# A change to a kernel

A Trainium2 kernel in Tile for eight cores. Each change is traced through the code before it is run; then its result is given, and at the end why.

## The inputs

From the reference program:

~~~python
kernel_name = 'mk_flamingo_gated_d1_seqx_r8_923132'
~~~

The reference program's inputs, by name, type and shape, before any split over the cores:

~~~text
x: bfloat16 [32, 64, 512]
ctx_4096: bfloat16 [32, 64, 512]
mask_1x1xSxS2_ff0: bfloat16 [1, 1, 64, 64]
g_xattn: bfloat16 [1]
g_ffn: bfloat16 [1]
L0_xattn_Wq: bfloat16 [4096, 512]
L0_xattn_Wk: bfloat16 [1024, 512]
L0_xattn_Wv: bfloat16 [1024, 512]
L0_xattn_Wo: bfloat16 [512, 4096]
L0_xattn_q_norm_w: bfloat16 [128]
L0_xattn_k_norm_w: bfloat16 [128]
L0_ffn_gate_w: bfloat16 [16, 512]
L0_ffn_w_gate_up: bfloat16 [16, 256, 512]
L0_ffn_w_down: bfloat16 [16, 512, 128]
L0_ffn_shared_w_gate_up: bfloat16 [1024, 512]
L0_ffn_shared_w_down: bfloat16 [512, 512]
~~~

## The kernel

This version passes the check below.

~~~python
from concourse import mybir
from concourse.masks import make_identity
import concourse.bass as bass
from concourse.libnrt import ArmIdentity
from concourse.kernels.custom_comms.operand import get_peer_info
BF = mybir.dt.bfloat16
F32 = mybir.dt.float32
FH = mybir.dt.float16
ALU = mybir.AluOpType
ACT = mybir.ActivationFunctionType
AX = mybir.AxisListType
PSUM = bass.MemoryType.PSUM
def input_shard_spec():
    C = ("core_a", "core_b", "hbm")
    return {
        "x": (C, None, None),
        "ctx_4096": (C, None, None),
        "L0_xattn_Wq": (C, None),
        "L0_xattn_Wv": (C, None),
        "L0_xattn_Wo": (None, C),
        "L0_ffn_w_gate_up": (C, None, None),
        "L0_ffn_w_down": (C, None, None),
        "L0_ffn_shared_w_gate_up": (C, None),
        "L0_ffn_shared_w_down": (C, None),
    }
def kernel(tc, ins, outs):
    nc = tc.nc
    out = outs[0]
    x, ctx = ins["x"], ins["ctx_4096"]
    Wq, Wk, Wv, Wo = (ins["L0_xattn_" + n] for n in ("Wq", "Wk", "Wv", "Wo"))
    GU, DN = ins["L0_ffn_w_gate_up"], ins["L0_ffn_w_down"]
    SGU, SD, GW = ins["L0_ffn_shared_w_gate_up"], ins["L0_ffn_shared_w_down"], ins["L0_ffn_gate_w"]
    mask = ins["mask_1x1xSxS2_ff0"]
    groups = [list(range(8))]
    NG = 8
    with (
        tc.sbuf_pool(name="per", bufs=1) as per,
        tc.sbuf_pool(name="wk", bufs=2) as wk,
        tc.tile_pool(name="psA", bufs=2, space=PSUM) as psA,
        tc.tile_pool(name="psB", bufs=1, space=PSUM) as psB,
    ):
        early_cm = tc.sbuf_pool(name="early", bufs=1)
        early = early_cm.__enter__()
        ctx_n = early.tile([128, 2, 512], BF, name="ctx_n")
        x_n = per.tile([128, 2, 512], BF, name="x_n")
        wq_n = early.tile([128, 4, 512], BF, name="wq_n")
        wk_n = early.tile([128, 8, 512], BF, name="wk_n")
        wv_n = early.tile([128, 512], BF, name="wv_n")
        wo_n = early.tile([128, 4, 512], BF, name="wo_n")
        gu_n = early.tile([128, 4, 512], BF, name="gu_n")
        dn_n = early.tile([128, 2, 4, 128], BF, name="dn_n")
        sgu_n = early.tile([128, 512], BF, name="sgu_n")
        sd_n = early.tile([64, 512], BF, name="sd_n")
        gw_n = early.tile([16, 512], BF, name="gw_n")
        maskt = per.tile([128, 64], BF, name="maskt")
        nw = per.tile([128, 2], BF, name="nw")
        gts = per.tile([128, 2], BF, name="gts")
        ctx_r = ctx[:, :, :].rearrange("(t b) s d -> (b s) t d", b=2)
        x_r = x[:, :, :].rearrange("(t b) s d -> (b s) t d", b=2)
        wk_r = Wk[:, :].rearrange("(a p) f -> p a f", p=128)
        nc.sync.dma_start(out=wq_n[:], in_=Wq[:, :].rearrange("(a p) f -> p a f", p=128))
        nc.scalar.dma_start(out=ctx_n[:], in_=ctx_r)
        nc.sync.dma_start(out=wk_n[:, 0:4, :], in_=wk_r[:, 0:4, :])
        nc.scalar.dma_start(out=x_n[:], in_=x_r)
        nc.sync.dma_start(out=wk_n[:, 4:8, :], in_=wk_r[:, 4:8, :])
        nc.sync.dma_start(out=wv_n[:], in_=Wv[:, :])
        ET = mybir.EngineType
        order_cm = tc.manual_schedule(engines={ET.PE, ET.Activation, ET.DVE, ET.Pool})
        order_cm.__enter__()
        ident = per.tile([128, 128], BF, name="ident")
        make_identity(nc, ident[:])
        ones1 = per.tile([128, 1], BF, name="ones1")
        nc.vector.memset(ones1[:], 1.0)
        mhalf = per.tile([128, 8], F32, name="mhalf")
        nc.vector.memset(mhalf[:], -0.5)
        identh = per.tile([128, 128], FH, name="identh")
        nc.vector.tensor_copy(out=identh[:], in_=ident[:])
        sel = per.tile([16, 16, 128], FH, name="sel")
        nc.vector.tensor_copy(out=sel[:], in_=ident[0:16, 0:16].unsqueeze(2).broadcast_to([16, 16, 128]))
        iota = per.tile([128, 16], F32, name="iota")
        nc.gpsimd.iota(iota[:], [[1, 16]], base=0, channel_multiplier=0, allow_small_or_imprecise_dtypes=True)
        ptz = [per.tile([128, 2, 4, 128], FH, name=f"ptz{i}") for i in range(2)]
        rot = [0]
        inatt = []
        def big(shape, dt, name):
            if inatt:
                return psB.tile(shape, dt, name=name, tag="op", bufs=2)
            rot[0] = (rot[0] + 1) % 6
            if rot[0] < 2:
                return psA.tile(shape, dt, name=name, tag="big")
            if rot[0] < 4:
                return psB.tile(shape, dt, name=name, tag="op", bufs=2)
            return psB.tile(shape, dt, name=name, tag=("sp", "pt")[rot[0] - 4])
        def evac(out_ap, in_ap, eng):
            if eng == "v":
                return nc.vector.tensor_copy(out=out_ap, in_=in_ap)
            return nc.scalar.copy(out=out_ap, in_=in_ap)
        def tr4(dst, src, eng, dt=BF, rows=128):
            ps = big([128, 4, rows], dt, "ps_tr")
            for kb in range(4):
                nc.tensor.transpose(ps[:, kb, :], src[:, kb * 128:(kb + 1) * 128], (ident if dt == BF else identh)[0:rows, 0:rows])
            return evac(dst, ps[:], eng)
        def tr8(T, col, srcs, eng, dt=BF):
            ps = big([128, 2, 4, 128], dt, "ps_tr")
            for a in range(2):
                for kb in range(4):
                    nc.tensor.transpose(ps[:, a, kb, :], srcs[a][:, kb * 128:(kb + 1) * 128], (ident if dt == BF else identh)[:])
            return evac(T[:, :, col:col + 256].rearrange("p k (a f) -> p a k f", f=128), ps[:], eng)
        wq_t = [early.tile([128, 4, 256], BF, name=f"wq_t{h}") for h in range(2)]
        wo_t = [early.tile([128, 2, 512], BF, name=f"wo_t{h}") for h in range(2)]
        wv_t = early.tile([128, 4, 128], BF, name="wv_t")
        gu_t = per.tile([128, 4, 512], BF, name="gu_t")
        m_t = per.tile([128, 1792], BF, name="m_t")
        wq_all = [per.tile([128, 8, 4, 256], BF, name=f"wq_all{h}") for h in range(2)]
        wo_all = [per.tile([128, 8, 2, 512], BF, name=f"wo_all{h}") for h in range(2)]
        wkT = early.tile([128, 4, 1024], BF, name="wkT")
        wvT = early.tile([128, 8, 4, 128], BF, name="wvT")
        ctxT = early.tile([128, 4, 256], BF, name="ctxT")
        xT = per.tile([128, 4, 256], FH, name="xT")
        gT = per.tile([128, 4, 16], BF, name="gT")
        def gather(cc, dst, src, sem):
            return cc.remote_dma_broadcast_einops(dst, src, remote_sem=sem, repeat="R p f -> S p R f")
        def prep_wq(h):
            for a in range(2):
                g = tr4(wq_t[h][:, :, a * 128:(a + 1) * 128], wq_n[:, 2 * h + a, :], "vs"[a])
            return g
        def prep_wo(h):
            for j in range(2):
                ps = big([128, 4, 128], BF, "ps_wo")
                for a in range(4):
                    nc.tensor.transpose(ps[:, a, :], wo_n[:, a, (2 * h + j) * 128:(2 * h + j + 1) * 128], ident[:])
                evac(wo_t[h][:, j, :], ps[:].rearrange("p a f -> p (a f)"), "vs"[j])
        def after(load, dep):
            tc.add_manual_dep(load.ins, dep.ins.name, mybir.DependencyInfo(mybir.DependencyClass.Sync, mybir.DependencyReason.DATA), reason="dma queue order")
        cc_cm = tc.collective(replica_groups=groups, shared_outs=[wq_all[0][:], wq_all[1][:], wo_all[0][:], wo_all[1][:], wvT[:]], sems=5)
        cc = cc_cm.__enter__()
        def send(i, dst, src):
            inc = gather(cc, dst, src, cc.sems[i])
            cc.wait_inc(cc.sems[i], inc, acquire=[dst])
        def send_wq(h):
            send((0, 2)[h], wq_all[h][:].rearrange("p r k f -> p r (k f)"), wq_t[h][:].rearrange("p k f -> p (k f)"))
        def send_wo(h):
            send(3 + h, wo_all[h][:].rearrange("p r h f -> p r (h f)"), wo_t[h][:].rearrange("p h f -> p (h f)"))
        prep_wq(0)
        send_wq(0)
        gate0 = prep_wq(1)
        d = nc.sync.dma_start(out=wo_n[:], in_=Wo[:, :].rearrange("(a p) f -> p a f", p=128))
        after(d, gate0)
        mask2 = mask[:, :, :, :].rearrange("a b q k -> (a b q) k")
        for h in range(2):
            d = nc.sync.dma_start(out=maskt[h * 64:h * 64 + 64, :], in_=mask2)
            after(d, gate0)
        for i in range(2):
            nc.gpsimd.memset(ptz[i][:], 0.0)
        def ln_stats(src):
            st = wk.tile([128, 6], F32, name="st")
            mv = wk.tile([128, 2], F32, name="mv")
            rs = wk.tile([128, 1], F32, name="rs")
            nc.vector.bn_stats(out=st[:], in_=src)
            nc.vector.bn_aggr(out=mv[:], in_=st[:])
            nc.vector.tensor_scalar(out=rs[:], in0=mv[:, 1:2], scalar1=1e-5, scalar2=None, op0=ALU.add)
            nc.gpsimd.tensor_tensor(out=rs[:], in0=rs[:], in1=mhalf[:, 0:1], op=ALU.pow)
            return mv, rs
        def ln_apply(src, dst, mvrs, lo=None):
            mv, rs = mvrs
            nc.vector.tensor_scalar(out=dst, in0=src, scalar1=mv[:, 0:1], scalar2=rs[:], op0=ALU.subtract, op1=ALU.mult)
            if lo is not None:
                f = wk.tile([128, 512], F32, name="lnf")
                nc.vector.tensor_scalar(out=f[:], in0=src, scalar1=mv[:, 0:1], scalar2=rs[:], op0=ALU.subtract, op1=ALU.mult)
                nc.gpsimd.tensor_tensor(out=lo, in0=f[:], in1=dst, op=ALU.subtract)
        xh = per.tile([128, 2, 512], FH, name="xh")
        wqk = per.tile([128, 1], F32, name="wqk")
        kT = per.tile([128, 8, 256], FH, name="kT")
        v_sb = per.tile([128, 2, 1024], FH, name="v_sb")
        kh = early.tile([128, 2, 1024], FH, name="kh")
        ksq = early.tile([128, 512], F32, name="ksq")
        kss = early.tile([128, 2, 8], F32, name="kss")
        kps = {}
        def k_mm(half, t):
            hs = slice(half * 512, half * 512 + 512)
            kp = psB.tile([128, 512], F32, name="kp", tag=f"acc{t}")
            for kb in range(4):
                nc.tensor.matmul(kp[:], ctxT[:, kb, t * 128:(t + 1) * 128], wkT[:, kb, hs], start=kb == 0, stop=kb == 3)
            kps[half, t] = kp
        def k_sq(half, t):
            kp = kps[half, t]
            for g in range(4):
                nc.scalar.activation(out=ksq[:, g * 128:(g + 1) * 128], in_=kp[:, g * 128:(g + 1) * 128], func=ACT.Square, accum_out=kss[:, t, half * 4 + g:half * 4 + g + 1])
            gs = slice(half * 4, half * 4 + 4)
            nc.vector.tensor_scalar(out=kss[:, t, gs], in0=kss[:, t, gs], scalar1=1.0 / 128, scalar2=1e-5, op0=ALU.mult, op1=ALU.add)
            nc.gpsimd.tensor_tensor(out=kss[:, t, gs], in0=kss[:, t, gs], in1=mhalf[:, 0:4], op=ALU.pow)
        def k_norm(half, t):
            hs = slice(half * 512, half * 512 + 512)
            gs = slice(half * 4, half * 4 + 4)
            return nc.vector.tensor_tensor(
                out=kh[:, t, hs].rearrange("p (g f) -> p g f", f=128),
                in0=kps[half, t][:].rearrange("p (g f) -> p g f", f=128),
                in1=kss[:, t, gs].unsqueeze(2).broadcast_to([128, 4, 128]), op=ALU.mult)
        def k_tr(half, t, name="ps_k"):
            gs = slice(half * 4, half * 4 + 4)
            ps = big([128, 4, 128], FH, name)
            for g in range(4):
                nc.tensor.transpose(ps[:, g, :], kh[:, t, (half * 4 + g) * 128:(half * 4 + g + 1) * 128], identh[:])
            nc.vector.tensor_scalar(out=kT[:, gs, t * 128:(t + 1) * 128], in0=ps[:], scalar1=wqk[:], scalar2=None, op0=ALU.mult)
        tr8(ctxT, 0, [ctx_n[:, 0, :], ctx_n[:, 1, :]], "v")
        tr8(wkT, 0, [wk_n[:, 0, :], wk_n[:, 1, :]], "s")
        tr8(wkT, 256, [wk_n[:, 2, :], wk_n[:, 3, :]], "v")
        mvrs = [ln_stats(x_n[:, t, :]) for t in range(2)]
        k_mm(0, 0)
        k_sq(0, 0)
        k_mm(0, 1)
        for t in range(2):
            ln_apply(x_n[:, t, :], xh[:, t, :], mvrs[t])
        tr8(wkT, 512, [wk_n[:, 4, :], wk_n[:, 5, :]], "v")
        k_sq(0, 1)
        gate1 = k_norm(0, 0)
        tr4(wv_t[:], wv_n[:], "s")
        send(1, wvT[:].rearrange("p r k f -> p r (k f)"), wv_t[:].rearrange("p k f -> p (k f)"))
        send_wq(1)
        with nc.allow_non_contiguous_dma(reason="tiny"):
            for d in (
                nc.sync.dma_start(out=nw[:, 0:1], in_=ins["L0_xattn_q_norm_w"][:].unsqueeze(1)),
                nc.sync.dma_start(out=nw[:, 1:2], in_=ins["L0_xattn_k_norm_w"][:].unsqueeze(1)),
                nc.sync.dma_start(out=gts[:, 0:1], in_=ins["g_xattn"][:].unsqueeze(0).broadcast_to([128, 1])),
                nc.sync.dma_start(out=gts[:, 1:2], in_=ins["g_ffn"][:].unsqueeze(0).broadcast_to([128, 1])),
            ):
                after(d, gate0)
        tr8(xT, 0, [xh[:, 0, :], xh[:, 1, :]], "v", dt=FH)
        tr8(wkT, 768, [wk_n[:, 6, :], wk_n[:, 7, :]], "s")
        k_mm(1, 0)
        gate2 = k_norm(0, 1)
        for d in (
            nc.sync.dma_start(out=gu_n[:], in_=GU[:, :, :].rearrange("e (a p) f -> p (e a) f", p=128)),
            nc.sync.dma_start(out=dn_n[:], in_=DN[:, :, :].rearrange("e (a p) f -> p e a f", p=128)),
            nc.sync.dma_start(out=sgu_n[:], in_=SGU[:, :]),
            nc.sync.dma_start(out=sd_n[:], in_=SD[:, :]),
            nc.sync.dma_start(out=gw_n[:], in_=GW[:, :]),
        ):
            after(d, gate2)
        nc.vector.tensor_tensor(out=wqk[:], in0=nw[:, 0:1], in1=nw[:, 1:2], op=ALU.mult)
        k_tr(0, 0)
        k_tr(0, 1)
        k_sq(1, 0)
        k_mm(1, 1)
        k_sq(1, 1)
        k_norm(1, 0)
        k_norm(1, 1)
        def prep_ffn(part):
            if part == 0:
                for a in range(2):
                    tr8(gu_t, a * 256, [gu_n[:, 2 * a, :], gu_n[:, 2 * a + 1, :]], "vs"[a])
                return
            tr4(m_t[:, 0:512].rearrange("p (k f) -> p k f", k=4), sgu_n[:], "v")
            tr4(m_t[:, 512:768].rearrange("p (k f) -> p k f", k=4), sd_n[:], "s", rows=64)
            ps = big([128, 8, 128], BF, "ps_dn")
            for e in range(2):
                for a in range(4):
                    nc.tensor.transpose(ps[:, e * 4 + a, :], dn_n[:, e, a, :], ident[:])
            evac(m_t[:, 768:1792].rearrange("p (a f) -> p a f", a=8), ps[:], "v")
            tr4(gT[:], gw_n[:], "s", rows=16)
        def v_proj(half):
            for t in range(2):
                hs = slice(half * 512, half * 512 + 512)
                vp = psB.tile([128, 512], F32, name="vp", tag="op", bufs=2)
                for kb in range(4):
                    nc.tensor.matmul(vp[:].rearrange("p (r f) -> p r f", r=4), ctxT[:, kb, t * 128:(t + 1) * 128], wvT[:, half * 4:half * 4 + 4, kb, :], start=kb == 0, stop=kb == 3)
                evac(v_sb[:, t, hs], vp[:], "vs"[t])
        oT = per.tile([128, 32, 256], FH, name="oT")
        acc = [psB.tile([128, 512], F32, name=f"at{t}", tag=f"acc{t}") for t in range(2)]
        st_ = [dict() for _ in range(NG)]
        def hi(i):
            return i // 4, 2 * (i % 4)
        def q_mm(i, hp):
            half, s0 = hi(i)
            qp = psA.tile([128, 2, 256], F32, name="qp", tag="big")
            for j in range(2):
                for kb in range(4):
                    nc.tensor.matmul(qp[:, j, :], wq_all[half][:, s0 + hp, kb, j * 128:(j + 1) * 128], xT[:, kb, :], start=kb == 0, stop=kb == 3)
            st_[i]["qp", hp] = qp
        def q_ev(i, hp):
            d = st_[i]
            if hp == 0:
                d["q"] = wk.tile([128, 4, 4, 64], FH, name="q_sb")
                d["q2"] = wk.tile([128, 4, 4, 64], BF, name="q2")
            qv = d["qp", hp][:].rearrange("p j (b s) -> p j b s", s=64)
            qo = d["q"][:, :, hp * 2:hp * 2 + 2, :].rearrange("p b j s -> p j b s")
            (nc.vector.tensor_copy if hp else nc.scalar.copy)(out=qo, in_=qv)
        def q_sq(i, hp):
            d = st_[i]
            nc.scalar.activation(out=d["q2"][:, :, hp * 2:hp * 2 + 2, :], in_=d["q"][:, :, hp * 2:hp * 2 + 2, :], func=ACT.Square)
        def s_mm(i):
            d = st_[i]
            _, s0 = hi(i)
            d["ssq"] = ssq = psB.tile([128, 8], F32, name="ssq", tag="pt")
            d["sp"] = sp = psB.tile([128, 8, 64], F32, name="sp", tag="sp")
            for hp in range(2):
                for b in range(4):
                    n = hp * 4 + b
                    nc.tensor.matmul(ssq[:, n:n + 1], d["q2"][:, b, hp * 2:hp * 2 + 2, :].rearrange("p j s -> p (j s)"), ones1[:], start=True, stop=True)
            for hp in range(2):
                for b in range(4):
                    n = hp * 4 + b
                    nc.tensor.matmul(sp[:, n, :], d["q"][:, b, hp * 2:hp * 2 + 2, :].rearrange("p j s -> p (j s)"), kT[:, s0 + hp, b * 64:(b + 1) * 64], start=True, stop=True)
        def c_rq(i):
            d = st_[i]
            d["rq"] = rq = wk.tile([128, 8], F32, name="rq")
            nc.vector.tensor_scalar(out=rq[:], in0=d["ssq"][:], scalar1=128e-5, scalar2=None, op0=ALU.add)
            nc.gpsimd.tensor_tensor(out=rq[:], in0=rq[:], in1=mhalf[:], op=ALU.pow)
        def c_t1(i):
            d = st_[i]
            d["t1"] = t1 = wk.tile([128, 8, 64], F32, name="t1")
            nc.vector.tensor_tensor(out=t1[:], in0=d["sp"][:], in1=d["rq"][:].unsqueeze(2).broadcast_to([128, 8, 64]), op=ALU.mult)
            nc.gpsimd.tensor_tensor(out=t1[:], in0=t1[:], in1=maskt[:].unsqueeze(1).broadcast_to([128, 8, 64]), op=ALU.add)
        def c_max(i):
            d = st_[i]
            d["nm"] = nm = wk.tile([128, 8], F32, name="nm")
            nc.vector.tensor_reduce(out=nm[:], in_=d["t1"][:], axis=AX.X, op=ALU.max)
        def c_sub(i):
            d = st_[i]
            t1 = d["t1"]
            nc.gpsimd.tensor_tensor(out=t1[:], in0=t1[:], in1=d["nm"][:].unsqueeze(2).broadcast_to([128, 8, 64]), op=ALU.subtract)
        def c_exp(i):
            d = st_[i]
            d["ex"] = ex = wk.tile([128, 8, 64], FH, name="ex")
            nc.scalar.activation(out=ex[:], in_=d["t1"][:], func=ACT.Exp)
        def c_pr(i):
            d = st_[i]
            ex = d["ex"]
            sm = wk.tile([128, 8], F32, name="sm")
            nc.vector.tensor_reduce(out=sm[:], in_=ex[:], axis=AX.X, op=ALU.add)
            nc.vector.reciprocal(out=sm[:], in_=sm[:])
            d["sm"] = sm
        def c_pr2(i):
            d = st_[i]
            ex, sm = d["ex"], d["sm"]
            d["pr"] = pr = wk.tile([128, 2, 4, 64], FH, name="pr")
            nc.vector.tensor_tensor(out=pr[:].rearrange("p h b k -> p (h b) k"), in0=ex[:], in1=sm[:].unsqueeze(2).broadcast_to([128, 8, 64]), op=ALU.mult)
        def pt_mm(i):
            d = st_[i]
            pt = psB.tile([128, 2, 2, 128], FH, name="pt", tag="pt")
            for t in range(2):
                for hp in range(2):
                    nc.tensor.transpose(pt[:, t, hp, :], d["pr"][:, hp, 2 * t:2 * t + 2, :].rearrange("p b k -> p (b k)"), identh[:])
            z = ptz[i % 2]
            for half in range(2):
                pp = slice(half * 64, half * 64 + 64)
                nc.scalar.copy(
                    out=z[pp, :, :, pp],
                    in_=pt[pp].rearrange("p t hp (j s) -> p t (hp j) s", s=64))
        def pv_mm(i):
            _, s0 = hi(i)
            z = ptz[i % 2]
            for t in range(2):
                op_ = psB.tile([128, 4, 128], F32, name="op_", tag="op", bufs=2)
                for hp in range(2):
                    nc.tensor.matmul(op_[:, 2 * hp:2 * hp + 2, :], v_sb[:, t, (s0 + hp) * 128:(s0 + hp + 1) * 128], z[:, t, 2 * hp:2 * hp + 2, :], start=True, stop=True)
                st_[i]["op", t] = op_
        def o_ev(i):
            for t in range(2):
                nc.scalar.copy(out=oT[:, i * 4:i * 4 + 4, t * 128:(t + 1) * 128], in_=st_[i]["op", t][:])
        def o_mm(t, i):
            half, s0 = hi(i)
            for j in range(4):
                hd = i * 4 + j
                nc.tensor.matmul(acc[t][:], oT[:, hd, t * 128:(t + 1) * 128], wo_all[half][:, s0 + j // 2, j % 2, :], start=hd == 0, stop=hd == 31)
        late_ = {}
        def open_ffn():
            cc_cm.__exit__(None, None, None)
            early_cm.__exit__(None, None, None)
            late_["cm"] = tc.tile_pool(name="late", bufs=1, reuse_waits="tile")
            late_["p"] = late_["cm"].__enter__()
            late_["gu"] = gu_all = late_["p"].tile([128, 8, 4, 512], BF, name="gu_all")
            late_["m"] = m_all = late_["p"].tile([128, 8, 1792], BF, name="m_all")
            with tc.collective(replica_groups=groups, shared_outs=[gu_all[:], m_all[:]], sems=2, stream="ffn") as c2:
                inc2 = gather(c2, gu_all[:].rearrange("p r k f -> p r (k f)"), gu_t[:].rearrange("p k f -> p (k f)"), c2.sems[0])
                inc3 = gather(c2, m_all[:], m_t[:], c2.sems[1])
                c2.wait_inc(c2.sems[0], inc2, acquire=[gu_all[:]])
                c2.wait_inc(c2.sems[1], inc3, acquire=[m_all[:]])
        fill = {4: [(0, 0)], 5: [(0, 1)], 6: [(0, 2)], 7: [(0, 3)], 8: [(1, 0), (1, 1), (0, 4), (1, 2)], 9: [(1, 3), (0, 5)], 10: [(1, 4), (0, 6)], 11: [(0, 7), (1, 5), (1, 6), (1, 7)]}
        inatt.append(1)
        tg = per.tile([128, 2], F32, name="tg")
        for i in range(NG + 4):
            j1, j2, j3, j4 = i - 1, i - 2, i - 3, i - 4
            has = lambda j: 0 <= j < NG
            if has(j2):
                c_max(j2)
            if has(i):
                q_mm(i, 0)
                q_ev(i, 0)
                q_sq(i, 0)
            if has(j4):
                pv_mm(j4)
            if has(j3):
                c_pr(j3)
            if i == 1:
                k_tr(1, 0)
                k_tr(1, 1)
            if has(j1):
                s_mm(j1)
                c_rq(j1)
            if has(j2):
                c_sub(j2)
            if has(j3):
                c_pr2(j3)
            if has(i):
                q_mm(i, 1)
                q_ev(i, 1)
            if has(j1):
                c_t1(j1)
            if has(j4):
                o_ev(j4)
            if has(j3):
                pt_mm(j3)
            if has(i):
                q_sq(i, 1)
            if has(j2):
                c_exp(j2)
            if i == 1:
                prep_wo(0)
                prep_wo(1)
                send_wo(0)
                send_wo(1)
            if i == 1:
                v_proj(0)
            if i == 2:
                v_proj(1)
                prep_ffn(0)
                prep_ffn(1)
            if i == 3:
                nc.scalar.activation(out=tg[:], in_=gts[:], func=ACT.Tanh)
                open_ffn()
            for c in fill.get(i, ()):
                o_mm(*c)
        order_cm.__exit__(None, None, None)
        late, late_cm, gu_all, m_all = late_["p"], late_["cm"], late_["gu"], late_["m"]
        at = acc
        inatt.clear()
        x1 = late.tile([128, 2, 512], F32, name="x1")
        x2h = late.tile([128, 2, 512], FH, name="x2h")
        x2T = late.tile([128, 4, 256], FH, name="x2T")
        x2l = late.tile([128, 2, 512], FH, name="x2l")
        x2lT = late.tile([128, 4, 256], FH, name="x2lT")
        cT = late.tile([16, 256], FH, name="cT")
        for t in range(2):
            nc.vector.scalar_tensor_tensor(out=x1[:, t, :], in0=at[t][:], scalar=tg[:, 0:1], in1=x_n[:, t, :], op0=ALU.mult, op1=ALU.add)
            ln_apply(x1[:, t, :], x2h[:, t, :], ln_stats(x1[:, t, :]), x2l[:, t, :])
            ps = big([128, 4, 128], FH, "ps_x2")
            for kb in range(4):
                nc.tensor.transpose(ps[:, kb, :], x2h[:, t, kb * 128:(kb + 1) * 128], identh[:])
            evac(x2T[:, :, t * 128:(t + 1) * 128], ps[:], "s")
        for t in range(2):
            ps = big([128, 4, 128], FH, "ps_x2")
            for kb in range(4):
                nc.tensor.transpose(ps[:, kb, :], x2l[:, t, kb * 128:(kb + 1) * 128], identh[:])
            evac(x2lT[:, :, t * 128:(t + 1) * 128], ps[:], "v")
            lp = psB.tile([128, 16], F32, name="lp", tag="pt")
            for part in range(2):
                for kb in range(4):
                    nc.tensor.matmul(lp[:], (x2T, x2lT)[part][:, kb, t * 128:(t + 1) * 128], gT[:, kb, :], start=part + kb == 0, stop=part + kb == 4)
            lg = wk.tile([128, 16], F32, name="lg")
            nc.vector.tensor_copy(out=lg[:], in_=lp[:])
            mx = wk.tile([128, 8], F32, name="mx")
            ix = wk.tile([128, 8], mybir.dt.uint32, name="ix")
            ixf = wk.tile([128, 2], F32, name="ixf")
            nc.vector.max(out=mx[:], in_=lg[:])
            nc.vector.max_index(out=ix[:], in_max=mx[:], in_values=lg[:])
            nc.vector.tensor_copy(out=ixf[:], in_=ix[:, 0:2])
            dd = wk.tile([128, 1], F32, name="dd")
            nc.vector.tensor_tensor(out=dd[:], in0=mx[:, 0:1], in1=mx[:, 1:2], op=ALU.subtract)
            nc.scalar.activation(out=dd[:], in_=dd[:], func=ACT.Tanh, scale=0.5)
            w12 = wk.tile([128, 2], F32, name="w12")
            nc.vector.tensor_scalar(out=w12[:, 0:1], in0=dd[:], scalar1=0.5, scalar2=0.5, op0=ALU.mult, op1=ALU.add)
            nc.vector.tensor_scalar(out=w12[:, 1:2], in0=dd[:], scalar1=-0.5, scalar2=0.5, op0=ALU.mult, op1=ALU.add)
            c1 = wk.tile([128, 16], F32, name="c1")
            c2 = wk.tile([128, 16], F32, name="c2")
            cb = wk.tile([128, 16], FH, name="cb")
            nc.vector.tensor_scalar(out=c1[:], in0=iota[:], scalar1=ixf[:, 0:1], scalar2=w12[:, 0:1], op0=ALU.is_equal, op1=ALU.mult)
            nc.vector.tensor_scalar(out=c2[:], in0=iota[:], scalar1=ixf[:, 1:2], scalar2=w12[:, 1:2], op0=ALU.is_equal, op1=ALU.mult)
            nc.vector.tensor_tensor(out=cb[:], in0=c1[:], in1=c2[:], op=ALU.add)
            cp = psB.tile([16, 128], FH, name="cp", tag="pt")
            nc.tensor.transpose(cp[:], cb[:], identh[:])
            nc.vector.tensor_copy(out=cT[:, t * 128:(t + 1) * 128], in_=cp[:])
        yp = [psB.tile([128, 512], F32, name="yp0", tag="acc0")]
        wq_flat = [w[:].rearrange("p r k f -> p (r k f)") for w in wq_all]
        acts = wq_flat[1][:, 0:5120].rearrange("p (i t) -> p i t", t=256)
        for i in range(20):
            gp = big([128, 2, 256], F32, "gp")
            for j in range(2):
                for kb in range(4):
                    if i < 4:
                        w = m_all[:, j * 4 + i, kb * 128:(kb + 1) * 128]
                    else:
                        r, el = (i - 4) // 2, (i - 4) % 2
                        o = el * 256 + j * 128
                        w = gu_all[:, r, kb, o:o + 128]
                    nc.tensor.matmul(gp[:, j, :], w, x2T[:, kb, :], start=kb == 0, stop=kb == 3)
            sg = wk.tile([128, 256], BF, name="sg")
            nc.scalar.activation(out=sg[:], in_=gp[:, 0, :], func=ACT.Silu)
            if i < 4:
                nc.vector.tensor_tensor(out=acts[:, i, :], in0=gp[:, 1, :], in1=sg[:], op=ALU.mult)
            else:
                e = i - 4
                if e % 2 == 0:
                    cbp = big([128, 2, 256], F32, "cbp")
                    for ee in range(2):
                        nc.tensor.matmul(cbp[:, ee, :], sel[:, e + ee, :], cT[:], start=True, stop=True)
                tm = wk.tile([128, 256], BF, name="tm")
                nc.vector.tensor_tensor(out=tm[:], in0=gp[:, 1, :], in1=sg[:], op=ALU.mult)
                nc.vector.tensor_tensor(out=acts[:, i, :], in0=cbp[:, e % 2, :], in1=tm[:], op=ALU.mult)
        y_bf = wq_flat[1][:, 5120:6144].rearrange("p (t f) -> p t f", t=2)
        y_all = [wq_flat[0][:, 0:4096].rearrange("p (r f) -> p r f", r=8)] + [wq_flat[0][:, 4096 + h * 2048:6144 + h * 2048].rearrange("p (r f) -> p r f", r=8) for h in range(2)]
        out_r = out[:, :, :].rearrange("(r t b) s d -> t (b s) r d", t=2, b=2)
        def down(ps, t, c0, cn):
            for i in range(20):
                if i < 4:
                    r0, rn = c0 // 64, cn // 64
                    w = m_all[:, r0:r0 + rn, 512 + i * 64:512 + (i + 1) * 64]
                    o = ps.rearrange("p (r f) -> p r f", r=rn)
                else:
                    r, el = (i - 4) // 2, (i - 4) % 2
                    w = m_all[:, r, 768 + el * 512 + c0:768 + el * 512 + c0 + cn]
                    o = ps
                nc.tensor.matmul(o, acts[:, i, t * 128:(t + 1) * 128], w, start=i == 0, stop=i == 19)
        at_logical = {a.logical: a.pa for a in (ArmIdentity(k, n=128) for k in range(128))}
        def ship(cc, n, t, c0, cn):
            src = y_bf[:, t, c0:c0 + cn]
            for arm in tc.SwitchCoreId([ET.Pool], n=128):
                rank = arm.logical % 8
                base = arm.logical - rank
                root = at_logical[base]
                if rank:
                    peer = get_peer_info(arm.pa, root)
                    cc.remote_dma(y_all[n][:, rank, :], src, remote_sem=cc.sems[n], pid=root.pnc, routing_id=root.rid, dma_engine_mask=peer.peer_dma_mask)
                else:
                    if n == 0:
                        cc.wait_entry_barrier(synchronizes=[y_all[n]])
                    total = sum(get_peer_info(at_logical[base + r], root).peer_dma_mask.bit_count() for r in range(1, 8))
                    cc.wait_inc(cc.sems[n], total, acquire=[y_all[n]])
            nc.scalar.dma_start(out=out_r[t][:, 0, c0:c0 + cn], in_=src)
            nc.sync.dma_start(out=out_r[t][:, 1:8, c0:c0 + cn], in_=y_all[n][:, 1:8, :])
        with tc.collective(replica_groups=groups, shared_outs=y_all, sems=3, stream="out") as cc:
            down(yp[0][:], 0, 0, 512)
            nc.vector.scalar_tensor_tensor(out=y_bf[:, 0, :], in0=yp[0][:], scalar=tg[:, 1:2], in1=x1[:, 0, :], op0=ALU.mult, op1=ALU.add)
            ship(cc, 0, 0, 0, 512)
            for h in range(2):
                yh = psB.tile([128, 256], F32, name="yh", tag=("acc1", "acc0")[h])
                down(yh[:], 1, h * 256, 256)
                nc.vector.scalar_tensor_tensor(out=y_bf[:, 1, h * 256:h * 256 + 256], in0=yh[:], scalar=tg[:, 1:2], in1=x1[:, 1, h * 256:h * 256 + 256], op0=ALU.mult, op1=ALU.add)
                ship(cc, 1 + h, 1, h * 256, 256)
        late_cm.__exit__(None, None, None)
~~~

## The check

Each version is built for the chip and then run in the instruction-level simulator with its race detector on. The run must end, and the outputs must be finite and agree with the reference within bounds. A version can fail by a data race, a semaphore race, a deadlock, NaN or inf, wrong values, a read of memory that it has not written, or a refusal by the build. The simulator fills memory that was never written with NaN and refuses most reads of bytes that still belong to an earlier tile. Tile gives a tile its slot at its first write; tiles of one tag take their slots in the order in which the code first writes them, while other ready work may be reordered; a deadlock over slots is found when the kernel is built. The race detector takes semaphore waits and drains, with what follows from them, as order. Queue order serves between TensorE's matmuls and transposes, except in the row-tile case below; on another engine it does not order a compute instruction's write after an earlier compute instruction's read, whatever the distance. It also counts as data races, when nothing orders them, two engines on one PSUM bank and 32-partition quadrant, reads included; two matmuls from different row tiles of one tiling mode into one bank and quadrant; and two Pool instructions in which different Q7 cores both read or both write the same 16 partitions, the cores being counted from each operand's start partition. A wait on an engine's compute instruction covers its earlier compute instructions. Most reads of SBUF or PSUM bytes last written under another tensor's name are refused, padding included.

## Change 1, to the kernel above

~~~diff
--- before.py
+++ after.py
@@ -227,7 +227,6 @@
                 after(d, gate0)
         tr8(xT, 0, [xh[:, 0, :], xh[:, 1, :]], "v", dt=FH)
         tr8(wkT, 768, [wk_n[:, 6, :], wk_n[:, 7, :]], "s")
-        k_mm(1, 0)
         gate2 = k_norm(0, 1)
         for d in (
             nc.sync.dma_start(out=gu_n[:], in_=GU[:, :, :].rearrange("e (a p) f -> p (e a) f", p=128)),
@@ -240,11 +239,6 @@
         nc.vector.tensor_tensor(out=wqk[:], in0=nw[:, 0:1], in1=nw[:, 1:2], op=ALU.mult)
         k_tr(0, 0)
         k_tr(0, 1)
-        k_sq(1, 0)
-        k_mm(1, 1)
-        k_sq(1, 1)
-        k_norm(1, 0)
-        k_norm(1, 1)
         def prep_ffn(part):
             if part == 0:
                 for a in range(2):
@@ -376,45 +370,56 @@
                 inc3 = gather(c2, m_all[:], m_t[:], c2.sems[1])
                 c2.wait_inc(c2.sems[0], inc2, acquire=[gu_all[:]])
                 c2.wait_inc(c2.sems[1], inc3, acquire=[m_all[:]])
-        fill = {4: [(0, 0)], 5: [(0, 1)], 6: [(0, 2)], 7: [(0, 3)], 8: [(1, 0), (1, 1), (0, 4), (1, 2)], 9: [(1, 3), (0, 5)], 10: [(1, 4), (0, 6)], 11: [(0, 7), (1, 5), (1, 6), (1, 7)]}
+        fill_a = {8: [(0, 4), (1, 2)], 9: [(1, 4), (0, 5)], 10: []}
+        fill_b = {4: [(0, 0)], 5: [(0, 1)], 6: [(0, 2)], 7: [(0, 3)], 8: [(1, 3)], 9: [(0, 6)], 10: [(0, 7), (1, 5), (1, 6), (1, 7)]}
         inatt.append(1)
         tg = per.tile([128, 2], F32, name="tg")
-        for i in range(NG + 4):
-            j1, j2, j3, j4 = i - 1, i - 2, i - 3, i - 4
+        for i in range(NG + 3):
+            j1, j2, j3 = i - 1, i - 2, i - 3
             has = lambda j: 0 <= j < NG
-            if has(j2):
-                c_max(j2)
+            if has(j3):
+                c_pr(j3)
+                c_pr2(j3)
             if has(i):
                 q_mm(i, 0)
                 q_ev(i, 0)
                 q_sq(i, 0)
-            if has(j4):
-                pv_mm(j4)
-            if has(j3):
-                c_pr(j3)
+            if i == 0:
+                k_mm(1, 0)
+                k_sq(1, 0)
             if i == 1:
                 k_tr(1, 0)
                 k_tr(1, 1)
             if has(j1):
-                s_mm(j1)
+                if i < NG:
+                    s_mm(j1)
                 c_rq(j1)
             if has(j2):
+                c_max(j2)
                 c_sub(j2)
             if has(j3):
-                c_pr2(j3)
+                pt_mm(j3)
+            if has(j2):
+                c_exp(j2)
             if has(i):
                 q_mm(i, 1)
                 q_ev(i, 1)
             if has(j1):
                 c_t1(j1)
-            if has(j4):
-                o_ev(j4)
+            if i == 0:
+                k_norm(1, 0)
+                k_mm(1, 1)
+                k_sq(1, 1)
+            for c in fill_a.get(i, ()):
+                o_mm(*c)
             if has(j3):
-                pt_mm(j3)
+                pv_mm(j3)
             if has(i):
                 q_sq(i, 1)
-            if has(j2):
-                c_exp(j2)
+            if has(j3):
+                o_ev(j3)
+            if i == 0:
+                k_norm(1, 1)
             if i == 1:
                 prep_wo(0)
                 prep_wo(1)
@@ -429,31 +434,35 @@
             if i == 3:
                 nc.scalar.activation(out=tg[:], in_=gts[:], func=ACT.Tanh)
                 open_ffn()
-            for c in fill.get(i, ()):
+            for c in fill_b.get(i, ()):
                 o_mm(*c)
-        order_cm.__exit__(None, None, None)
+            if i == NG - 1:
+                s_mm(i)
+                o_mm(1, 0)
+                o_mm(1, 1)
         late, late_cm, gu_all, m_all = late_["p"], late_["cm"], late_["gu"], late_["m"]
         at = acc
         inatt.clear()
         x1 = late.tile([128, 2, 512], F32, name="x1")
-        x2h = late.tile([128, 2, 512], FH, name="x2h")
-        x2T = late.tile([128, 4, 256], FH, name="x2T")
+        x2h = xh
+        x2T = xT
         x2l = late.tile([128, 2, 512], FH, name="x2l")
         x2lT = late.tile([128, 4, 256], FH, name="x2lT")
         cT = late.tile([16, 256], FH, name="cT")
-        for t in range(2):
+        silu_warm = wk.tile([128, 1], F32, name="silu_warm")
+        nc.scalar.activation(out=silu_warm[:], in_=mhalf[:, 0:1], func=ACT.Silu)
+        def ln2_a(t):
             nc.vector.scalar_tensor_tensor(out=x1[:, t, :], in0=at[t][:], scalar=tg[:, 0:1], in1=x_n[:, t, :], op0=ALU.mult, op1=ALU.add)
-            ln_apply(x1[:, t, :], x2h[:, t, :], ln_stats(x1[:, t, :]), x2l[:, t, :])
-            ps = big([128, 4, 128], FH, "ps_x2")
-            for kb in range(4):
-                nc.tensor.transpose(ps[:, kb, :], x2h[:, t, kb * 128:(kb + 1) * 128], identh[:])
-            evac(x2T[:, :, t * 128:(t + 1) * 128], ps[:], "s")
-        for t in range(2):
-            ps = big([128, 4, 128], FH, "ps_x2")
-            for kb in range(4):
-                nc.tensor.transpose(ps[:, kb, :], x2l[:, t, kb * 128:(kb + 1) * 128], identh[:])
-            evac(x2lT[:, :, t * 128:(t + 1) * 128], ps[:], "v")
-            lp = psB.tile([128, 16], F32, name="lp", tag="pt")
+            return ln_stats(x1[:, t, :])
+        def x2_tr(t, src, dst):
+            for h in range(2):
+                ps = big([128, 2, 128], FH, "ps_x2")
+                for k in range(2):
+                    kb = 2 * h + k
+                    nc.tensor.transpose(ps[:, k, :], src[:, t, kb * 128:(kb + 1) * 128], identh[:])
+                evac(dst[:, 2 * h:2 * h + 2, t * 128:(t + 1) * 128], ps[:], "vs"[h])
+        def router_a(t):
+            lp = psB.tile([128, 16], F32, name="lp", tag=f"acc{t}")
             for part in range(2):
                 for kb in range(4):
                     nc.tensor.matmul(lp[:], (x2T, x2lT)[part][:, kb, t * 128:(t + 1) * 128], gT[:, kb, :], start=part + kb == 0, stop=part + kb == 4)
@@ -463,11 +472,11 @@
             ix = wk.tile([128, 8], mybir.dt.uint32, name="ix")
             ixf = wk.tile([128, 2], F32, name="ixf")
             nc.vector.max(out=mx[:], in_=lg[:])
-            nc.vector.max_index(out=ix[:], in_max=mx[:], in_values=lg[:])
-            nc.vector.tensor_copy(out=ixf[:], in_=ix[:, 0:2])
             dd = wk.tile([128, 1], F32, name="dd")
             nc.vector.tensor_tensor(out=dd[:], in0=mx[:, 0:1], in1=mx[:, 1:2], op=ALU.subtract)
             nc.scalar.activation(out=dd[:], in_=dd[:], func=ACT.Tanh, scale=0.5)
+            nc.vector.max_index(out=ix[:], in_max=mx[:], in_values=lg[:])
+            nc.vector.tensor_copy(out=ixf[:], in_=ix[:, 0:2])
             w12 = wk.tile([128, 2], F32, name="w12")
             nc.vector.tensor_scalar(out=w12[:, 0:1], in0=dd[:], scalar1=0.5, scalar2=0.5, op0=ALU.mult, op1=ALU.add)
             nc.vector.tensor_scalar(out=w12[:, 1:2], in0=dd[:], scalar1=-0.5, scalar2=0.5, op0=ALU.mult, op1=ALU.add)
@@ -477,14 +486,18 @@
             nc.vector.tensor_scalar(out=c1[:], in0=iota[:], scalar1=ixf[:, 0:1], scalar2=w12[:, 0:1], op0=ALU.is_equal, op1=ALU.mult)
             nc.vector.tensor_scalar(out=c2[:], in0=iota[:], scalar1=ixf[:, 1:2], scalar2=w12[:, 1:2], op0=ALU.is_equal, op1=ALU.mult)
             nc.vector.tensor_tensor(out=cb[:], in0=c1[:], in1=c2[:], op=ALU.add)
-            cp = psB.tile([16, 128], FH, name="cp", tag="pt")
+            return cb
+        def router_b(t, cb):
+            cp = psB.tile([16, 128], FH, name="cp", tag=f"acc{t}")
             nc.tensor.transpose(cp[:], cb[:], identh[:])
             nc.vector.tensor_copy(out=cT[:, t * 128:(t + 1) * 128], in_=cp[:])
-        yp = [psB.tile([128, 512], F32, name="yp0", tag="acc0")]
         wq_flat = [w[:].rearrange("p r k f -> p (r k f)") for w in wq_all]
         acts = wq_flat[1][:, 0:5120].rearrange("p (i t) -> p i t", t=256)
-        for i in range(20):
-            gp = big([128, 2, 256], F32, "gp")
+        sgs, tms, cbps = {}, {}, {}
+        def up(i, t=None):
+            ts = slice(0, 256) if t is None else slice(t * 128, t * 128 + 128)
+            n = ts.stop - ts.start
+            gp = big([128, 2, n], F32, "gp")
             for j in range(2):
                 for kb in range(4):
                     if i < 4:
@@ -493,20 +506,49 @@
                         r, el = (i - 4) // 2, (i - 4) % 2
                         o = el * 256 + j * 128
                         w = gu_all[:, r, kb, o:o + 128]
-                    nc.tensor.matmul(gp[:, j, :], w, x2T[:, kb, :], start=kb == 0, stop=kb == 3)
-            sg = wk.tile([128, 256], BF, name="sg")
-            nc.scalar.activation(out=sg[:], in_=gp[:, 0, :], func=ACT.Silu)
-            if i < 4:
-                nc.vector.tensor_tensor(out=acts[:, i, :], in0=gp[:, 1, :], in1=sg[:], op=ALU.mult)
-            else:
-                e = i - 4
-                if e % 2 == 0:
-                    cbp = big([128, 2, 256], F32, "cbp")
-                    for ee in range(2):
-                        nc.tensor.matmul(cbp[:, ee, :], sel[:, e + ee, :], cT[:], start=True, stop=True)
-                tm = wk.tile([128, 256], BF, name="tm")
-                nc.vector.tensor_tensor(out=tm[:], in0=gp[:, 1, :], in1=sg[:], op=ALU.mult)
-                nc.vector.tensor_tensor(out=acts[:, i, :], in0=cbp[:, e % 2, :], in1=tm[:], op=ALU.mult)
+                    nc.tensor.matmul(gp[:, j, :], w, x2T[:, kb, ts], start=kb == 0, stop=kb == 3)
+            if i not in sgs:
+                sgs[i] = wk.tile([128, 256], BF, name="sg", bufs=4)
+                tms[i] = acts[:, i, :] if i < 4 else wk.tile([128, 256], BF, name="tm", bufs=4)
+            sg = sgs[i]
+            nc.scalar.activation(out=sg[:, ts], in_=gp[:, 0, :], func=ACT.Silu)
+            nc.vector.tensor_tensor(out=tms[i][:, ts], in0=gp[:, 1, :], in1=sg[:, ts], op=ALU.mult)
+        def combine(i):
+            e = i - 4
+            if e % 2 == 0:
+                cbps[0] = big([128, 2, 256], F32, "cbp")
+                for ee in range(2):
+                    nc.tensor.matmul(cbps[0][:, ee, :], sel[:, e + ee, :], cT[:], start=True, stop=True)
+            nc.vector.tensor_tensor(out=acts[:, i, :], in0=cbps[0][:, e % 2, :], in1=tms[i][:], op=ALU.mult)
+        mr = ln2_a(0)
+        ln_apply(x1[:, 0, :], x2h[:, 0, :], mr, x2l[:, 0, :])
+        x2_tr(0, x2h, x2T)
+        mr = ln2_a(1)
+        for i in range(4):
+            up(i, 0)
+        x2_tr(0, x2l, x2lT)
+        ln_apply(x1[:, 1, :], x2h[:, 1, :], mr, x2l[:, 1, :])
+        cb0 = router_a(0)
+        up(4, 0)
+        x2_tr(1, x2h, x2T)
+        up(5, 0)
+        for i in range(4):
+            up(i, 1)
+        router_b(0, cb0)
+        x2_tr(1, x2l, x2lT)
+        cb1 = router_a(1)
+        up(4, 1)
+        up(5, 1)
+        up(6)
+        router_b(1, cb1)
+        combine(4)
+        combine(5)
+        up(7)
+        for i in range(6, 20):
+            combine(i)
+            if i + 2 < 20:
+                up(i + 2)
+        order_cm.__exit__(None, None, None)
         y_bf = wq_flat[1][:, 5120:6144].rearrange("p (t f) -> p t f", t=2)
         y_all = [wq_flat[0][:, 0:4096].rearrange("p (r f) -> p r f", r=8)] + [wq_flat[0][:, 4096 + h * 2048:6144 + h * 2048].rearrange("p (r f) -> p r f", r=8) for h in range(2)]
         out_r = out[:, :, :].rearrange("(r t b) s d -> t (b s) r d", t=2, b=2)
@@ -539,6 +581,7 @@
             nc.scalar.dma_start(out=out_r[t][:, 0, c0:c0 + cn], in_=src)
             nc.sync.dma_start(out=out_r[t][:, 1:8, c0:c0 + cn], in_=y_all[n][:, 1:8, :])
         with tc.collective(replica_groups=groups, shared_outs=y_all, sems=3, stream="out") as cc:
+            yp = [psB.tile([128, 512], F32, name="yp0", tag="acc0")]
             down(yp[0][:], 0, 0, 512)
             nc.vector.scalar_tensor_tensor(out=y_bf[:, 0, :], in0=yp[0][:], scalar=tg[:, 1:2], in1=x1[:, 0, :], op0=ALU.mult, op1=ALU.add)
             ship(cc, 0, 0, 0, 512)
~~~

### Trace

1. Hunks in order.
 - Hunks 1-2: `k_mm(1, 0)`, `k_sq(1, 0)`, `k_mm(1, 1)`, `k_sq(1, 1)`, `k_norm(1, 0)`, `k_norm(1, 1)` leave the prologue (tags acc0, acc1; `kh`, `ksq`, `kss`).
 - Hunk 3: the attention loop has NG + 3 trips, a new stage order, `fill_a`/`fill_b`, and the half-1 k work at trip 0. `s_mm(7)` moves to the end of trip 7, and `order_cm.__exit__` disappears from the loop's end. `x2h = xh` and `x2T = xT` replace late tiles, `silu_warm` is new, and the LN2 code becomes functions. `lp` takes tag `acc{t}`.
 - Hunks 4-5: `max_index` moves down; `cp` takes `acc{t}`; the `yp0` creation leaves this place.
 - Hunk 6: `up(i, t)` works on half tokens. `sg` and `tm` have bufs=4 and are kept in `sgs`/`tms`; `combine` and a hand-written sequence follow, then `order_cm.__exit__`.
 - Hunk 7: `yp0` is made inside the last collective.

2. Does the moved k work upset acc0/acc1? First writes on acc0 run kp(0,0), kp(1,0), at0, lp0, cp0, yp0, yh. kp(0,0) is last read by `gate1 = k_norm(0, 0)`, before trip 0. kp(1,0) is last read by `k_norm(1, 0)` in trip 0, and at0 is first written at trip 4 by `o_mm(0, 0)`. On acc1, kp(0,1) ends at `gate2`, kp(1,1) ends at `k_norm(1, 1)` in trip 0, and at1 starts at trip 7. `k_tr(1, 0)` and `k_tr(1, 1)` read `kh` at trip 1, after both norms. `early` is closed at trip 3 by `open_ffn`. Each slot's last user comes before the next tile's first write.

3. Do the fills cover every head once and after its data? For t=0: 0 to 3 at trips 4 to 7, 4 at trip 8, 5 and 6 at trip 9, 7 at trip 10. For t=1: 0, 1 at trip 7; 2, 3 at trip 8; 4 at trip 9; 5, 6, 7 at trip 10. `o_ev(j3)` gives head group i-3 at trip i. (0,5) in `fill_a[9]` uses trip 8's `o_ev(5)`; (0,6) in `fill_b[9]` follows `o_ev(6)` in the same trip; (0,7) follows `o_ev(7)` at trip 10. Group 0 comes first and group 7 last for both t, so `start=hd == 0` and `stop=hd == 31` stay at the ends of the accumulation.

4. Does the stage order break slots "pt", "sp" or the wk pairs? Middle trip 5: `c_pr(2)` reads ex(2) from trip 4's `c_exp(2)`. `s_mm(4)` writes ssq(4) in pt and sp(4); `c_rq(4)` reads ssq(4); only then does `pt_mm(2)` take the pt slot. The z copies free it before trip 6. t1(4) is written in trip 5, and t1(2) was last read by trip 4's `c_exp(2)`, so two buffers suffice. Last special case: at trip 7 `s_mm(7)` comes after `q_sq(7, 1)`, and sp(6) has been read by `c_t1(6)`. At trip 8 `if i < NG` skips `s_mm` and `c_rq(7)` uses the earlier ssq, before `pt_mm(5)` wants pt. Every dependence points backwards in the program.

5. Are `xh` and `xT` free for reuse, and legal? `xT` is FH [128, 4, 256], last read by `q_mm(7, 1)`, and `xh` is last read by `tr8(xT, ...)`. The shapes and dtypes equal those of the removed tiles, and the code uses the same tensor names throughout, so the later reads see bytes written under that name. Space: late loses 2048 + 2048 bytes, while wk gains 2 × 512 for sg, 2 × 512 for tm and two padded slots for `silu_warm`. The late peak goes down.

6. Is `lp` on `acc{t}` safe? `router_a(0)` writes after `ln2_a(0)` read at0, and `router_a(1)` after `ln2_a(1)` read at1. lp0 is copied to `lg` before `router_b(0, cb0)` writes cp. That sequence closes.

7. Is the cbp tile alive across other `big` calls? From combine(6): cbp, then `up(8)` takes one further rotation position, then `combine(7)` reads cbp. The rotation comes back to a position after six calls, so nothing takes its slot in between. The tm tiles: up(4), up(5), up(6) hold three, combine(4) and combine(5) free two, and up(7) takes the fourth. After that at most two are pending. Four buffers hold them.

8. Do four sg buffers hold? The lines are `if i not in sgs: sgs[i] = wk.tile([128, 256], BF, name="sg", bufs=4)`, then `nc.scalar.activation(out=sg[:, ts], ...)` and a `tensor_tensor` that reads `sg[:, ts]`. All these tiles have one name from one call site, so they share four slots.
 - `for i in range(4): up(i, 0)` first writes sg(0), sg(1), sg(2), sg(3). All four slots are taken. Only columns 0 to 127 are written.
 - `cb0 = router_a(0)`, then `up(4, 0)`: 4 is not in `sgs`, so a fifth sg is created, and its Silu is its first write.
 - That write needs one of the slots that sg(0) to sg(3) hold. A tile is released after all its accessors.
 - sg(0), like sg(1) to sg(3), has more accessors: `for i in range(4): up(i, 1)` finds 0 in `sgs` and uses the same tile for columns 128 to 255. That loop is written after both `up(4, 0)` and `up(5, 0)`.

9. Could the order be turned round so that `up(0, 1)` runs first? `order_cm` is `tc.manual_schedule(engines={ET.PE, ET.Activation, ET.DVE, ET.Pool})`, and its exit now stands after the whole up/combine sequence. ScalarE therefore keeps the written order: Silu of up(4, 0), evacuation copies of `x2_tr(1, x2h, x2T)`, Silu of up(5, 0), then Silu of up(0, 1). The first waits for a slot, and none comes free before the last, with its VectorE reader. PE does not help either: `up(4, 0)`'s matmuls precede those of up(0, 1), but the stuck instruction is the ScalarE write. `manual_schedule` fixes ScalarE's order, so the wait cannot be passed on the engine. The cycle is: sg(4) first write → release of sg(0) → up(0, 1) Silu → sg(4) write in ScalarE order, and likewise through sg(1) to sg(3).

10. Is the same true further on? sg(5) would ask for a slot too, with the same cycle. tm is not affected for i < 4, because `tms[i] = acts[:, i, :]`. The `yp0` creation inside the collective changes only the place of the call; its first write in `down` follows both cp uses of acc0.

11. Weighing: steps 2 to 7 show ordered, backward-pointing dependences, and no illegal operand was met. Step 8 gives a fifth sg while four are live, and step 9 removes the only schedule that could free one. The cycle is independent of timing and stands in the slot allocation, so the build should report it before anything is simulated. Forecast: a deadlock over the sg slots at `up(4, 0)`.

Verdict before the run: it deadlocks (chance of passing: 4 in 100).

### Result

The version deadlocked.

~~~text
concourse.bass_interp.DeadlockException: Deadlock detected!
Tile sg_1271 (needed by I-1273, InstActivation from kernel.py::514) is waiting for a slot of tag 'sg' (without tag= or offset=, a tile's tag is its name) of pool 'wk' (bufs=4); all of that tag's slots are held by sg_1182, sg_1194, sg_1206, sg_1218.
If the tiles on a line above must be live at the same time, raise bufs= for their tag or give some of them another tag.
Core 0, ins I-1274, InstTensorTensor from kernel.py::515 deadlocked waiting for instruction I-1273, InstActivation from kernel.py::514 to complete in instruction I-1274
Core 0, ins I-1278, InstTensorCopy from kernel.py::96 deadlocked waiting for instruction I-1274, InstTensorTensor from kernel.py::515 to start in instruction I-1278
Core 0, ins I-1282, InstTensorCopy from kernel.py::97 deadlocked waiting for instruction I-1273, InstActivation from kernel.py::514 to start in instruction I-1282
Core 0, ins I-1294, InstActivation from kernel.py::514 deadlocked waiting for instruction I-1282, InstTensorCopy from kernel.py::97 to start in instruction I-1294
Core 0, ins I-1294, InstActivation from kernel.py::514 deadlocked waiting for instruction I-1273, InstActivation from kernel.py::514 to start in instruction I-1294
Core 0, ins I-1295, InstTensorTensor from kernel.py::515 deadlocked waiting for instruction I-1294, InstActivation from kernel.py::514 to complete in instruction I-1295
Core 0, ins I-1295, InstTensorTensor from kernel.py::515 deadlocked waiting for instruction I-1274, InstTensorTensor from kernel.py::515 to start in instruction I-1295
Core 0, ins I-1295, InstTensorTensor from kernel.py::515 deadlocked waiting for instruction I-1278, InstTensorCopy from kernel.py::96 to start in instruction I-1295
Core 0, ins I-1297, InstMatmult from kernel.py::509 deadlocked waiting for instruction I-1278, InstTensorCopy from kernel.py::96 to complete in instruction I-1297
Core 0, ins I-1298, InstMatmult from kernel.py::509 deadlocke
~~~

## Trying a fix

Steps 8 and 9 found this fault: `sg_1271` at I-1273 wants a slot of tag `sg` (bufs=4), held by `sg_1182`, `sg_1194`, `sg_1206`, `sg_1218` until the later `up(0, 1)` to `up(3, 1)`. Six tiles are live once `up(5, 0)` writes, so six slots cure it without reordering.

~~~diff
--- before.py
+++ after.py
@@ -509,5 +509,5 @@
                     nc.tensor.matmul(gp[:, j, :], w, x2T[:, kb, ts], start=kb == 0, stop=kb == 3)
             if i not in sgs:
-                sgs[i] = wk.tile([128, 256], BF, name="sg", bufs=4)
+                sgs[i] = wk.tile([128, 256], BF, name="sg", bufs=6)
                 tms[i] = acts[:, i, :] if i < 4 else wk.tile([128, 256], BF, name="tm", bufs=4)
             sg = sgs[i]
~~~

Tiles 0 to 5 get a slot each; `up(0, 1)` to `up(3, 1)` free four before `up(6)` asks. The `tm` tag peaks at four, its present count. Two more slots cost 1024 bytes per partition; the late peak still stays below that of the passing kernel, since the change gave back 4096 bytes there and took about 2112. A second fault hidden in the reordered attention loop or the PSUM rotation is the remaining risk, but those dependences point backwards. Chance of passing: 88 in 100.

The patched version passed the check.

The run bears out that six slots suffice: with `bufs=6` the build finds no deadlock, and the race and value checks pass. The try's sentence that the `tm` tag peaks at four is wrong: at most three tiles of that tag, tm(4), tm(5) and tm(6), are live at once, because `combine(4)` and `combine(5)` are written before `up(7)`. Its four slots are one more than it needs. It was not run on a chip. The patch cures the fault and keeps the whole change; it gives up 1024 bytes per partition. Writing `up(4, 0)` and `up(5, 0)` after the `up(i, 1)` loop would need no fifth slot at once, but would give up that interleaving; this was not tried.

## Why change 1 failed

The deciding rule stands in the message: tiles of one tag share its `bufs` slots. A tile's release waits for all its accessors, and the manual schedule forbids reordering that would bring the last one forward. Before the change each pass made a fresh `sg` whose only reader was in the same pass, so no tile of that tag outlived its pass and two buffers sufficed.

On a chip. The build stops while the instructions are being ordered, so no program exists and nothing reaches a chip.

The trace in hindsight. The forecast was right. Step 8 decided it by counting a fifth first write against four live tiles, and step 9 closed the cycle with the late `order_cm.__exit__`.

Step 2's "Each slot's last user comes before the next tile's first write" stands: its list for acc0 is complete, and on acc1 kp, at1, lp, cp and yh follow one another in the same way. Step 7's conclusion that four tm buffers suffice also holds: tm(7) is the fourth tile, but it is first written after two combines, when only tm(6) is still pending.

Three details are wrong, and the forecast rests on none of them. Step 1's hunk numbers are false from hunk 3 on, because the diff has eight hunks: the removed `order_cm.__exit__`, `x2h = xh` and the LN2 functions are in hunk 4, `max_index` in hunk 5, `cp` in hunk 6, `up` in hunks 6 and 7, and the new `yp0` line in hunk 8. Step 9 puts the "evacuation copies" of `x2_tr` on ScalarE, but `"vs"[h]` sends the first to VectorE and only the second to ScalarE. Step 10 speaks of "both cp uses of acc0", but only the `cp` of `router_b(0)` is on acc0; that of `router_b(1)` is on acc1.

The patched version keeps `bufs=4` for tm and differs only in the `bufs` of `sg`, so its pass found no fault for the check in what steps 2 to 7 examined.

To carry over. When a change makes a pool tile live longer and the order of its accessors is fixed, count at each first write of its tag the earlier tiles of that tag that still have an accessor to come. That count plus one must not exceed `bufs` where, as here, each counted tile has an accessor behind that first write in the fixed order of the same engine.
